# A change to a kernel

A Trainium2 kernel in raw Bass. Each change is traced through the code before it is run; then its result is given, and at the end why.

## The inputs

From the reference program:

~~~python
kernel_name = 'mk_gnn_ffn_d1_gnn_r64_0a989c'
~~~

The reference program's inputs, by name, type and shape:

~~~text
x: float32 [10000, 512]
src: int32 [5000]
dst: int32 [5000]
edge_attr_64: float32 [5000, 64]
L0_gnn_W1: float32 [1088, 512]
L0_gnn_b1: float32 [512]
L0_gnn_W2: float32 [512, 512]
L0_gnn_b2: float32 [512]
L0_gnn_W3: float32 [1024, 512]
L0_gnn_b3: float32 [512]
L0_gnn_W4: float32 [512, 512]
L0_gnn_b4: float32 [512]
L0_gnn_gamma: float32 [512]
L0_gnn_beta: float32 [512]
L0_ffn_W1: float32 [32, 512]
L0_ffn_b1: float32 [32]
L0_ffn_W2: float32 [32, 32]
L0_ffn_b2: float32 [32]
L0_ffn_W3: float32 [512, 32]
L0_ffn_b3: float32 [512]
~~~

## The kernel

This version passes the check below. Parts that the changes do not touch are left out, as marked.

~~~python
import concourse.bass as bass
from concourse import mybir
from contextlib import ExitStack
def gnn_ffn_kernel(
    nc: bass.Bass,
    x: bass.AP,
    src_cols: bass.AP,
    dst: bass.AP,
    dst_cols: bass.AP,
    edge_attr: bass.AP,
    W1: bass.AP,
    b1: bass.AP,
# ... lines 13 to 33 left out
):
# ... lines 35 to 40 left out
    N, D = x.shape
    E = dst.shape[0]
    DE = edge_attr.shape[1]
    H = F_b1.shape[0]
    P = 125
    S = 4
    R = P * S
    KD = D // 128
    KF = 2 * KD + 1
    NE = E // R
# ... lines 51 to 53 left out
    EXP_MAX = 4.0e8
    SPLIT = 112
    HIGH = 2.0 ** 32
    DT = 1.0 / (N - 1)
    G = 4
# ... lines 59 to 66 left out
    with ctx:
# ... lines 68 to 73 left out
        banks = [psum(f"bank{i}") for i in range(8)]
# ... lines 75 to 99 left out
        row_cols = sb("row_cols", [128, 7, KD])
        rule = sb("rule", [KV, NQ])
        fb3 = sb("fb3", [128, KD])
        fb1 = sb("fb1", [128, 1])
        fb2 = sb("fb2", [128, 1])
        fW2 = sb("fW2", [128, 128])
        blocks = sb("blocks", [128, 128])
        groups_before = sb("groups_before", [128, 128])
        M_T = sb("M_T", [H, H])
        M_half = sb("M_half", [128, 128])
        M_full = sb("M_full", [128, 128])
        M_six = sb("M_six", [128, 128])
        M_one = sb("M_one", [128, 128])
        slope = sb("slope", [128, 1])
        bias_half = sb("bias_half", [128, 1])
        bias_full = sb("bias_full", [128, 1])
# ... lines 116 to 118 left out
        y0b3 = sb("y0b3", [128, KD, 2])
# ... lines 120 to 174 left out
        earlier = sb("earlier", [P, P])
# ... lines 176 to 215 left out
        node_staging = sb_in(staged_nodes)("node_staging", [128, 2, KD, D])
# ... lines 217 to 229 left out
        fW1T = sb("fW1T", [128, KD, 128])
        fW3 = sb("fW3", [128, KD, 128])
# ... lines 232 to 257 left out
        for name in (
# ... lines 259 to 262 left out
            "n_staged1 n_staged n_hi n_lo x_in x_in1 x_in2 x_in3 agg_in agg_in1 xs_done xv_done ln_var ln_rstd xf_done "
# ... lines 264 to 266 left out
            "o_set  o_mat_up o_mats o_slope_up o_slope y0_stat y0_guess y0_newton y0_made y0T_up y0T "
# ... lines 268 to 270 left out
            "o_consts_in o_mats_in o_b3_in o_rule_in row_steps row_sides row_newton row0_sum pre_ln pre_newton "
# ... lines 272 to 308 left out
        O_EARLY = 2 + 3 * G + 1
        O_MATS = 2 * G + 3
        O_RULE = 3 * G
        O_SET = 5 + G + G * (G - 1) // 2
# ... lines 313 to 315 left out
        LAST = (4, 5, 0, 1)
# ... lines 317 to 365 left out
        def _(sp):
# ... lines 367 to 378 left out
            for to, of in (
# ... lines 380 to 384 left out
            ):
                sp.dma_start(to, of, allow_slow_non_contiguous=True).then_inc(s["smalls_in"], 16)
# ... lines 387 to 395 left out
            sp.wait_ge(s["o_set"], 5)
            for to, of in (
                [(fb3[:, :], F_b3.rearrange("(k p) -> p k", p=128)), (rule[:, :], node_rule), (row_x[:, :], x[0:1, :])]
                + [(fb1[H * g:H * (g + 1), :], F_b1.rearrange("(h a) -> h a", a=1)) for g in range(G)]
                + [(fb2[H * g:H * (g + 1), :], F_b2.rearrange("(h a) -> h a", a=1)) for g in range(G)]
                + [(fW2[H * g:H * (g + 1), H * g:H * (g + 1)], F_W2T) for g in range(G)]
            ):
                sp.dma_start(to, of, allow_slow_non_contiguous=True).then_inc(s["o_consts_in"], 16)
# ... lines 404 to 435 left out
            for n in range(2):
                sp.dma_start(node_staging[:, n, :, :], node_pieces[n][0]).then_inc(s[("n_staged", "n_staged1")[n]], 16)
            sp.wait_ge(s["layer_up"], 2 * KD * (NE - 1) + KD)
            for g in range(G):
                sp.dma_start(fW1T[:, :, H * g:H * (g + 1)], F_W1T.rearrange("(k p) h -> p k h", p=128),
                             allow_slow_non_contiguous=True).then_inc(s["o_mats_in"], 16)
                sp.dma_start(fW3[:, :, H * g:H * (g + 1)], F_W3.rearrange("(k p) h -> p k h", p=128),
                             allow_slow_non_contiguous=True).then_inc(s["o_mats_in"], 16)
            for part in range(3):
                sp.dma_start(steps_in[H * part:H * (part + 1), :], F_W3T).then_inc(s["o_mats_in"], 16)
# ... lines 446 to 465 left out
            sp.wait_ge(s["row_steps"], 8)
# ... lines 467 to 470 left out
            for g in range(G):
                cols = slice(g * T, (g + 1) * T)
                for to, of, rows_of in ((0, 0, NQ), (NQ, H, KV - H), (NQ + KV - H, NQ, H - NQ - (KV - H))):
                    sp.dma_start(ruleT[H * g + to:H * g + to + rows_of, :], time_rule[of:of + rows_of, cols]).then_inc(s["o_rule_in"], 16)
            sp.wait_ge(s["row_steps"], 18)
# ... lines 476 to 480 left out
            for to, of in enumerate((3, 4, 1, 1, 2)):
                sp.dma_start(steps_in[3 * H + to:3 * H + to + 1, :], b3_parts(of)).then_inc(s["y0_row"], 16)
# ... lines 483 to 527 left out
        def _(pool):
# ... lines 529 to 540 left out
            nc.gpsimd.memset(blocks[:, :], 0.0).then_inc(s["o_set"], 1)
            nc.gpsimd.memset(groups_before[:, :], 0.0).then_inc(s["o_set"], 1)
            nc.gpsimd.memset(fW2[:, :], 0.0).then_inc(s["o_set"], 1)
            nc.gpsimd.memset(V[:, :], 0.0).then_inc(s["o_set"], 1)
            nc.gpsimd.memset(hq[:, :], 0.0).then_inc(s["o_set"], 1)
            pool.wait_ge(s["o_set"], 5)
# ... lines 547 to 572 left out
            def scatter(i, q, first=False, last=False):
# ... lines 574 to 576 left out
                nc.gpsimd.indirect_dma_start(
                    message_sums[:, :], bass.IndirectOffsetOnAxis(ap=(sum_row_last if last else sum_row_i)[:, q:q + 1], axis=0),
                    zsum[0:P, q, :], None, compute_op=ALU.add,
# ... lines 580 to 601 left out
            o_set = 5
            for g in range(G):
                pool.wait_ge(s["o_set"], o_set)
                nc.gpsimd.memset(blocks[H * g:H * (g + 1), H * g:H * (g + 1)], 1.0).then_inc(s["o_set"], 1)
                o_set += 1
                for later in range(g + 1, G):
                    pool.wait_ge(s["o_set"], o_set)
# ... lines 609 to 611 left out
                    ).then_inc(s["o_set"], 1)
                    o_set += 1
            pool.wait_ge(s["o_set"], O_SET)
# ... lines 615 to 622 left out
            def nodes(j, b):
                for q in range(S):
                    n = S * j + q
                    at_x, at_y = has_x(j, q, 6), has(j, q, -5)
                    if at_x or at_y:
# ... lines 628 to 634 left out
                        nc.gpsimd.tensor_scalar(var_eps[:, q, at], mv[:, q, at, 1], EPS, 1.0, ALU.add, ALU.mult).then_inc(s["ln_var"], 1)
# ... lines 636 to 644 left out
                    if has(j, q, -6):
# ... lines 646 to 652 left out
                        nc.gpsimd.tensor_tensor(ob[:, c, w, :], ob[:, c, w, :], yb[:, w, :], ALU.add).then_inc(s["yx_done"], 1)
                    if has(j, q, 2):
# ... lines 655 to 659 left out
                        nc.gpsimd.tensor_tensor(xnb[:, c, w, :], xraw[:, c, w, :], b4_bc[:, :], ALU.add).then_inc(s["xnb_done"], 1)
            run_nodes(pool, nodes)
        @block.scalar
        def _(act):
            def split_high(n, to, of):
                nc.scalar.activation(to, of, ACT.Copy).then_inc(s["split_hi"], 1)
# ... lines 666 to 677 left out
            def rows_rstd(i):
# ... lines 679 to 681 left out
                nc.scalar.activation(e_rstd[:, :], e_lnv[:, :], ACT.Exp, scale=-0.5).then_inc(s["ln_guess"], 1)
# ... lines 683 to 685 left out
            def rows_norm(i, part):
                act.wait_ge(s["newton"], 6 * (i + 1))
                for a in (2 * part, 2 * part + 1):
                    nc.scalar.activation(rows[:, a, :], rows[:, a, :], ACT.Identity, bias=e_shift[:, a:a + 1],
                                         scale=e_rstd[:, a:a + 1]).then_inc(s["rows_normed"], 1)
# ... lines 691 to 710 left out
            def factor(n, m):
                r = tmp[:, m % 2, 0:R]
                act.wait_ge(s["exp_done"], n + 1)
                nc.scalar.activation(r, r, ACT.Square, bias=high_col[:, :], scale=HIGH).then_inc(s["sq_done"], 1)
                act.wait_ge(s["sq_done"], n + 1)
                nc.scalar.activation(r, r, ACT.Ln, bias=half_col[:, :], scale=0.5 / HIGH ** 2).then_inc(s["log_done"], 1)
                act.wait_ge(s["log_done"], n + 1)
                nc.scalar.activation(r, r, ACT.Exp, scale=-1.0).then_inc(s["r_done"], 1)
            def high(n, m, to):
                act.wait_ge(s["m_done"], n + 1)
                nc.scalar.activation(to[:, m, :], tmp[:, 4 + m % 2, 0:R], ACT.Copy).then_inc(s["hi_done"], 1)
# ... lines 722 to 790 left out
            def row_guess(n, at):
                act.wait_ge(s["row_steps"], n)
                nc.scalar.activation(row_s[:, at, 0:1], row_mv[:, at, 1:2], ACT.Ln, bias=eps_col[0:1, :]).then_inc(s["row_steps"], 1)
                act.wait_ge(s["row_steps"], n + 1)
                nc.scalar.activation(row_s[:, at, 1:2], row_s[:, at, 0:1], ACT.Exp, scale=-0.5).then_inc(s["row_steps"], 1)
            def update_weights(n):
                act.wait_ge(s[("n_staged", "n_staged1")[n]], 16)
                nc.scalar.activation(node_pieces[n][1], node_staging[:, n, :, :], ACT.Copy).then_inc(s["n_hi"], 1)
# ... lines 799 to 811 left out
            z_high(NE - 1, 0, at=LAST[0])
            z_high(NE - 1, 1, at=LAST[1])
            for q in range(2, S):
                z_high(NE - 1, q, at=LAST[q])
                sums_out(NE - 1, q - 2, at=LAST[q - 2])
            for q in range(S - 2, S):
                sums_out(NE - 1, q, at=LAST[q])
            act.wait_ge(s["row_steps"], 11)
            nc.scalar.activation(row_cols[:, 3, :], row_cols[:, 2, :], ACT.Exp).then_inc(s["row_steps"], 1)
            act.wait_ge(s["row_steps"], 14)
            nc.scalar.activation(row_cols[:, 5, :], row_cols[:, 4, :], ACT.Ln, bias=two_col[:, :]).then_inc(s["row_steps"], 1)
            act.wait_ge(s["row_steps"], 15)
            nc.scalar.activation(row_cols[:, 5, :], row_cols[:, 5, :], ACT.Exp, scale=-1.0).then_inc(s["row_steps"], 1)
            act.wait_ge(s["o_mats_in"], 16 * O_MATS)
# ... lines 826 to 831 left out
            nc.scalar.activation(rstd[:, :, 0], shift[:, :, 0], ACT.Exp, scale=-0.5).then_inc(s["pre_ln"], 1)
            row_guess(21, 1)
            act.wait_ge(s["pre_newton"], 6)
            for q in range(S):
                nc.scalar.activation(xraw[:, 0, q, :], xraw[:, 0, q, :], ACT.Identity, bias=shift[:, q, 0:1],
                                     scale=rstd[:, q, 0:1]).then_inc(s["xn_done"], 1)
# ... lines 838 to 840 left out
            nc.scalar.activation(y0_s[:, 1:2], y0_s[:, 0:1], ACT.Exp, scale=-0.5).then_inc(s["y0_guess"], 1)
            act.wait_ge(s["o_consts_in"], 16 * O_EARLY)
# ... lines 843 to 848 left out
            def picard(it):
                act.wait_ge(s["q_a"], it + 1)
                nc.scalar.activation(gq[:, :], banks[0][0:H, 0:NQ], ACT.Tanh, bias=fb1[0:H, :]).then_inc(s["q_g"], 1)
# ... lines 852 to 860 left out
            act.wait_ge(s["o_slope"], 3)
            for n in range(len(STAGES) + STAGE_LAG):
                if n < len(STAGES):
                    st, c = STAGES[n]
                    bias = (fb1, bias_half, bias_half, bias_full)[st]
# ... lines 866 to 899 left out
            def nodes(j, b):
                for q in range(S):
# ... lines 902 to 910 left out
                    if has(j, q, 0):
                        act.wait_ge(s["ne_done"], n + 1)
                        nc.scalar.activation(mish[:, k, :], mish[:, k, :], ACT.Square, bias=high_col[:, :],
                                             scale=HIGH).then_inc(s["nq_done"], 1)
                        act.wait_ge(s["nq_done"], n + 1)
                        nc.scalar.activation(mish[:, k, :], mish[:, k, :], ACT.Ln, bias=half_col[:, :],
                                             scale=0.5 / HIGH ** 2).then_inc(s["nl_done"], 1)
                        act.wait_ge(s["nl_done"], n + 1)
                        nc.scalar.activation(mish[:, k, :], mish[:, k, :], ACT.Exp, scale=-1.0).then_inc(s["nr_done"], 1)
                    if has_x(j, q, 5):
# ... lines 921 to 923 left out
                        nc.scalar.activation(xraw[:, c, w, :], xraw[:, c, w, :], ACT.Identity, bias=shift[:, f, 0:1],
                                             scale=rstd[:, f, 0:1]).then_inc(s["xn_done"], 1)
# ... lines 926 to 930 left out
                    if has(j, q, -6):
                        m, w, f = n - 6, (q - 6) % S, (q + 3) % S
                        act.wait_ge(s["yf_done"], m + 1)
                        nc.scalar.activation(yb[:, w, :], yb[:, w, :], ACT.Identity, bias=shift[:, f, 1:2],
                                             scale=rstd[:, f, 1:2]).then_inc(s["yn_done"], 1)
# ... lines 936 to 943 left out
        def _(dve):
# ... lines 945 to 958 left out
            def refine(small, var, chain, count):
                v, r, sq = small
                nc.vector.tensor_scalar(v, var, EPS, None, ALU.add).then_inc(s[chain], 1)
# ... lines 962 to 965 left out
                nc.vector.tensor_scalar(sq, sq, -0.5, 1.5, ALU.mult, ALU.add).then_inc(s[chain], 1)
# ... lines 967 to 1004 left out
            def message2(i, m):
# ... lines 1006 to 1009 left out
                nc.vector.scalar_tensor_tensor(w, banks[m][:, 0:R], b2_col[:, m:m + 1], r, ALU.add,
# ... lines 1011 to 1013 left out
                nc.vector.scalar_tensor_tensor(v, banks[m][:, 0:R], b2_col[:, m:m + 1], w, ALU.add,
                                               ALU.subtract).then_inc(s["m_done"], 1)
            def low(n, m, high, to):
                dve.wait_ge(s["hi_done"], n + 1)
                nc.vector.tensor_tensor(to[:, m, :], tmp[:, 4 + m % 2, 0:R], high[:, m, :].bitcast(f32),
# ... lines 1019 to 1041 left out
            def window(i, z=True, t=True, first=False):
                n = 2 * KD * i + KD - 1
                for q in range(S):
                    if z:
                        z_low(i - 1, q)
# ... lines 1047 to 1049 left out
                    if z and q:
                        row0_add(i - 1, q - 1, first and q == 1)
# ... lines 1052 to 1055 left out
            def layer2(i, z=True, t=True, ahead=True):
# ... lines 1057 to 1061 left out
                for m in range(KD):
# ... lines 1063 to 1065 left out
                    if z and m == 0:
                        row0_add(i - 1, S - 1)
# ... lines 1068 to 1085 left out
            def sum_rows(i):
# ... lines 1087 to 1090 left out
                nc.vector.tensor_reduce(n_earlier[:, :], same_earlier, AX.X, ALU.add).then_inc(s["seg"], 1)
                nc.vector.tensor_scalar(to_spare[:, :], dcol_f[:, :], -1.0, spare_row[:, :], ALU.mult, ALU.add).then_inc(s["seg"], 1)
# ... lines 1093 to 1097 left out
            def sum_rows_out(i):
                if not (isinstance(i, int) and i == 0):
                    dve.wait_ge(s["scattered"], 16 * S * i)
                nc.vector.tensor_tensor(sum_row_i[:, :], sum_row[:, :], dcol_f[:, :], ALU.add).then_inc(s["sumrow_made"], 1)
            def row0_add(i, q, first=False):
                if first:
                    dve.wait_ge(s["table_filled"], 16 * FILLS)
                dve.wait_ge(s["c_out"], S * i + q + 1)
                if not first:
                    wait_apart(dve, s["row0_sum"], S * i + q)
                nc.vector.tensor_tensor(b3_bc[96:P + 1, :], b3_bc[96:P + 1, :], zsum[96:P + 1, q, :], ALU.add).then_inc(s["row0_sum"], 1)
            def z_low(i, q, at=None):
                dve.wait_ge(s["z_hi"], S * i + q + 1)
                bank = banks[4 + q % 2 if at is None else at]
                nc.vector.tensor_tensor(zl[:, q % 2, :], bank[0:P, :], zh[:, q % 2, :].bitcast(f32),
                                        ALU.subtract).then_inc(s["z_lo"], 1)
            for part in range(S):
                rows_stats(0, part)
            rows_aggregate(0)
            rows_factors(0)
            rows_norm(0, 0)
            rows_norm(0, 1)
            for g in range(NT):
                group(0, g, first=True)
                if g == 1:
                    edge_weights(0)
            edge_weights(1)
            dve.wait_ge(s["bias_rows"], 2)
            attr_weights()
            edge_weights(3)
            edge_weights(4)
            layer1(0, seg=False, first=True)
            window(0, z=False)
            layer2(0, z=False)
            layer1(1)
            window(1, first=True)
            layer2(1)
            with dve.Fori(2, NE - 2) as i:
                layer1(i)
                window(i)
                layer2(i)
            layer1(NE - 2)
            window(NE - 2)
            layer2(NE - 2, ahead=False)
            def row_wait(n):
                dve.wait_ge(s["row_steps"], n)
            def update_weights(n):
                _, hi, lo = node_pieces[n]
                dve.wait_ge(s["n_hi"], n + 1)
                nc.vector.tensor_tensor(lo, node_staging[:, n, :, :], hi.bitcast(f32), ALU.subtract).then_inc(s["n_lo"], 1)
            layer1(NE - 1, ahead=False)
            z_low(NE - 2, 0)
            sum_rows_out(NE - 2)
            low(2 * KD * (NE - 1) + KD - 1, KD - 1, h1h, h1l)
            dve.wait_ge(s["o_consts_in"], 16 * O_EARLY)
            nc.vector.bn_stats(row_st[:, 0, :], row_x[:, :]).then_inc(s["row_steps"], 1)
            row_wait(1)
            nc.vector.bn_aggr(row_mv[:, 0, :], row_st[:, 0, :]).then_inc(s["row_steps"], 1)
            z_low(NE - 2, 1)
            row0_add(NE - 2, 0)
            update_weights(0)
            z_low(NE - 2, 2)
            row0_add(NE - 2, 1)
            row_wait(4)
            refine((row_s[:, 0, 2:3], row_s[:, 0, 1:2], row_s[:, 0, 3:4]), row_mv[:, 0, 1:2], "row_newton", 0)
            nc.vector.tensor_scalar(row_norm[:, :], row_x[:, :], row_mv[:, 0, 0:1], row_s[:, 0, 1:2],
                                    ALU.subtract, ALU.mult).then_inc(s["row_steps"], 1)
            z_low(NE - 2, 3)
            row0_add(NE - 2, 2)
            update_weights(1)
            row_wait(5)
            nc.vector.tensor_tensor(row_norm_b4[:, :], row_norm[:, :], b4_bc[0:1, :], ALU.add).then_inc(s["row_sides"], 1)
            n0 = 2 * KD * (NE - 1) + KD
            message2(NE - 1, 0)
            row0_add(NE - 2, S - 1)
            row_wait(6)
            nc.vector.tensor_copy(row_cols[:, 0, :], banks[6][:, 0:KD]).then_inc(s["row_steps"], 1)
            nc.vector.tensor_tensor(row_x_beta[:, :], row_x[:, :], beta_bc[0:1, :], ALU.add).then_inc(s["row_sides"], 1)
            message2(NE - 1, 1)
            low(n0, 0, msgh, msgl)
            shared(NE - 1)
            message2(NE - 1, 2)
            low(n0 + 1, 1, msgh, msgl)
            message2(NE - 1, 3)
            low(n0 + 2, 2, msgh, msgl)
# ... lines 1183 to 1202 stand in the diff
                z_low(NE - 1, q, LAST[q])
# ... lines 1204 to 1209 stand in the diff
            nc.vector.tensor_scalar(row_cols[:, 3, :], row_cols[:, 3, :], EXP_MAX, None, ALU.min).then_inc(s["row_steps"], 1)
            row_wait(13)
            nc.vector.scalar_tensor_tensor(row_cols[:, 4, :], row_cols[:, 3, :], 2.0, row_cols[:, 3, :], ALU.add,
                                           ALU.mult).then_inc(s["row_steps"], 1)
            row_wait(14)
            nc.vector.tensor_tensor(row_cols[:, 6, :], row_cols[:, 2, :], row_cols[:, 4, :], ALU.mult).then_inc(s["row_sides"], 1)
# ... lines 1216 to 1221 stand in the diff
                    nc.vector.bn_stats(stats[:, q, 0, :], xraw[:, 0, q, :]).then_inc(s["xs_done"], 1)
            dve.wait_ge(s["xs_done"], S)
            for q in range(S):
                nc.vector.bn_aggr(mv[:, q, 0, :], stats[:, q, 0, :]).then_inc(s["xv_done"], 1)
            nc.vector.memset(zeros[:, :], 0.0).then_inc(s["sums_set"], 1)
            nc.vector.memset(Pex[:, 0:1], 0.0).then_inc(s["sums_set"], 1)
            nc.vector.memset(y0b3_wide[:, :, :], 0.0).then_inc(s["y0_wide"], 1)
            wide = y0b3_wide[:, :, :].rearrange("p k (g c) -> p k g c", c=H)
            dve.wait_ge(s["y0_wide"], 1)
            nc.vector.tensor_copy(wide[:, :, :, NQ + 1], fb3[:, :].unsqueeze(2).to_broadcast([128, KD, G])).then_inc(s["y0_wide"], 1)
            dve.wait_ge(s["pre_ln"], 2)
            refine((var_eps[:, :, 0], rstd[:, :, 0], shift[:, :, 0]), mv[:, :, 0, 1], "pre_newton", 0)
            nc.vector.scalar_tensor_tensor(shift[:, :, 0], mv[:, :, 0, 0], -1.0, rstd[:, :, 0], ALU.mult,
                                           ALU.mult).then_inc(s["pre_newton"], 1)
            row_wait(18)
            nc.vector.tensor_tensor(row_y[:, :], banks[3][0:1, :], row_norm_b4[:, :], ALU.add).then_inc(s["row_steps"], 1)
            row_wait(19)
            nc.vector.bn_stats(row_st[:, 1, :], row_y[:, :]).then_inc(s["row_steps"], 1)
            row_wait(20)
            nc.vector.bn_aggr(row_mv[:, 1, :], row_st[:, 1, :]).then_inc(s["row_steps"], 1)
            row_wait(23)
            refine((row_s[:, 1, 2:3], row_s[:, 1, 1:2], row_s[:, 1, 3:4]), row_mv[:, 1, 1:2], "row_newton", 5)
            nc.vector.tensor_scalar(row_y[:, :], row_y[:, :], row_mv[:, 1, 0:1], row_s[:, 1, 1:2],
                                    ALU.subtract, ALU.mult).then_inc(s["row_steps"], 1)
            row_wait(24)
            nc.vector.tensor_tensor(row_y[:, :], row_y[:, :], gamma_bc[0:1, :], ALU.mult).then_inc(s["row_steps"], 1)
            row_wait(25)
            nc.vector.tensor_tensor(y0_x1[:, :], row_y[:, :], row_x_beta[:, :], ALU.add).then_inc(s["y0_stat"], 1)
            dve.wait_ge(s["y0_stat"], 1)
            nc.vector.bn_stats(y0_st[:, :], y0_x1[:, :]).then_inc(s["y0_stat"], 1)
            dve.wait_ge(s["y0_stat"], 2)
            nc.vector.bn_aggr(y0_mv[:, :], y0_st[:, :]).then_inc(s["y0_stat"], 1)
            dve.wait_ge(s["y0_stat"], 3)
            dve.wait_ge(s["y0_guess"], 2)
            refine((y0_s[:, 2:3], y0_s[:, 1:2], y0_s[:, 3:4]), y0_mv[:, 1:2], "y0_newton", 0)
            nc.vector.tensor_scalar(y0[:, :], y0_x1[:, :], y0_mv[:, 0:1], y0_s[:, 1:2],
                                    ALU.subtract, ALU.mult).then_inc(s["y0_made"], 1)
            dve.wait_ge(s["y0_made"], 1)
            nc.vector.tensor_tensor(y0_beta[:, :], y0[:, :], beta_bc[0:1, :], ALU.add).then_inc(s["y0_made"], 1)
            dve.wait_ge(s["y0T_up"], 1)
            nc.vector.tensor_copy(y0b3[:, :, 0], banks[2][:, 0:KD]).then_inc(s["y0T"], 1)
            dve.wait_ge(s["y0_wide"], 2)
            nc.vector.tensor_copy(wide[:, :, :, NQ], banks[2][:, 0:KD].unsqueeze(2).to_broadcast([128, KD, G])).then_inc(s["y0_wide"], 1)
            dve.wait_ge(s["a_up"], 2)
            nc.vector.tensor_copy(a0[:, :], banks[3][:, 0:1]).then_inc(s["a_made"], 1)
            nc.vector.tensor_copy(V[H:KV, :], banks[4][H:KV, 0:H]).then_inc(s["V_made"], 1)
            four = [v[:, :].rearrange("p (g c) -> p g c", g=G) for v in (V_const, V_guess, V_minus, blocks)]
            def parts_low():
                dve.wait_ge(s["rhs_hi"], 2)
                nc.vector.tensor_tensor(steps_rhs[2 * H:3 * H, :], steps_in[2 * H:3 * H, :],
                                        steps_rhs[2 * H:3 * H, :].bitcast(f32), ALU.subtract).then_inc(s["rhs_lo"], 1)
                nc.vector.tensor_tensor(b3_parts(2).bitcast(f32r), b3_parts(0), b3_parts(1), ALU.subtract).then_inc(s["rhs_lo"], 1)
                dve.wait_ge(s["rhs_hi"], 3)
                nc.vector.tensor_tensor(b3_parts(4).bitcast(f32r), y0_beta[:, :], b3_parts(3), ALU.subtract).then_inc(s["rhs_lo"], 1)
            def x_low(c, w, count):
                dve.wait_ge(s["xt_hi"], count)
                cols = slice(w * P, (w + 1) * P)
                nc.vector.tensor_tensor(xTl[c][:, :, cols], turned_of(4), xTh[c][:, :, cols].bitcast(f32),
                                        ALU.subtract).then_inc(s["xt_lo"], 1)
            def picard(it):
                dve.wait_ge(s["q_v"], it + 1)
                nc.vector.tensor_copy(V[0:NQ, :], banks[2][0:NQ, 0:H]).then_inc(s["V_made"], 1)
            for it in range(S):
                picard(it)
                x_low(0, it, it + 1)
                if it == 0:
                    dve.wait_ge(s["wide_up"], 1)
                    nc.vector.tensor_tensor(four[0], banks[6][:, 0:H].unsqueeze(1).to_broadcast([128, G, H]), four[3],
                                            ALU.mult).then_inc(s["V_wide"], 1)
                    parts_low()
            with dve.Fori(S, PICARD) as it:
                picard(it)
            dve.wait_ge(s["wide_up"], 2)
# ... lines 1295 to 1299 left out
            nc.vector.tensor_tensor(V_guess[:, :], V_guess[:, :], V_const[:, :], ALU.add).then_inc(s["V_wide"], 1)
# ... lines 1301 to 1303 left out
            def running_sum(c):
# ... lines 1305 to 1309 left out
                nc.vector.tensor_tensor_scan(Pex[:, 1 + c * C:1 + (c + 1) * C], zeros[:, :], Ssum[:, c, :],
                                             Pex[:, c * C:c * C + 1], ALU.add, ALU.add).then_inc(s["scan_done"], 1)
            for n in range(NC, len(STAGES) + SUM_LAG):
                if n < len(STAGES):
# ... lines 1314 to 1318 left out
                    nc.vector.tensor_tensor(zst[:, n % 2, :], banks[n % 4][:, 0:C], A_guess[:, c * C:(c + 1) * C],
                                            ALU.add).then_inc(s["st_zs"], 1)
                for m in ((n - SUM_LAG,) if n > NC else range(n - SUM_LAG + 1)):
# ... lines 1322 to 1328 left out
                    elif st < 3:
                        op = nc.vector.scalar_tensor_tensor(S_c, h, 2.0, S_c, ALU.mult, ALU.add)
                    else:
                        op = nc.vector.tensor_tensor(S_c, h, S_c, ALU.add)
# ... lines 1333 to 1336 left out
            def offsets():
# ... lines 1338 to 1340 left out
                nc.vector.tensor_scalar(Pex[:, 0:T], Pex[:, 0:T], off[:, :], DT / 6, ALU.add, ALU.mult).then_inc(s["pg_made"], 1)
# ... lines 1342 to 1345 left out
            def checked_steps():
# ... lines 1347 to 1355 left out
                with dve.If(checked == 0):
                    nc.vector.memset(seq_P[:, :], 0.0).then_inc(s["sq_sum"], 1)
                    nc.vector.tensor_tensor(seq_a[:, :], a0[0:H, :], fb1[0:H, :], ALU.add).then_inc(s["sq_set"], 1)
                    dve.wait_ge(s["sq_set"], 1)
                    dve.wait_ge(s["sq_sum"], 1)
                    with dve.Fori(0, N // C) as b:
                        wait_apart(dve, s["sq_in"], 16 * (b + 1))
                        with dve.Fori(0, C) as i:
                            t = b * C + i
                            nc.vector.tensor_scalar(seq_blk[:, bass.ds(i, 1)], seq_P[:, :], DT / 6, None, ALU.mult).then_inc(s["sq_blk"], 1)
                            nc.vector.tensor_scalar(seq_bias[:, 0:1], seq_t[:, bass.ds(i, 1)], slope[0:H, :], seq_a[:, :],
                                                    ALU.mult, ALU.add).then_inc(s["sq_blk"], 1)
                            dve.wait_ge(s["sq_blk"], 3 * t + 2)
                            nc.vector.tensor_scalar(seq_bias[:, 1:2], slope[0:H, :], DT / 2, seq_bias[:, 0:1],
                                                    ALU.mult, ALU.add).then_inc(s["sq_blk"], 1)
                            nc.vector.tensor_scalar(seq_bias[:, 2:3], slope[0:H, :], DT, seq_bias[:, 0:1],
                                                    ALU.mult, ALU.add).then_inc(s["sq_bias"], 1)
                            dve.wait_ge(s["sq_h"], 4 * t + 4)
                            nc.vector.tensor_tensor(seq_S[:, 0:1], seq_h[:, 1:2], seq_h[:, 2:3], ALU.add).then_inc(s["sq_set"], 1)
                            dve.wait_ge(s["sq_set"], 3 * t + 2)
                            nc.vector.scalar_tensor_tensor(seq_S[:, 1:2], seq_S[:, 0:1], 2.0, seq_h[:, 0:1],
                                                           ALU.mult, ALU.add).then_inc(s["sq_set"], 1)
                            dve.wait_ge(s["sq_set"], 3 * t + 3)
                            nc.vector.tensor_tensor(seq_S[:, 2:3], seq_S[:, 1:2], seq_h[:, 3:4], ALU.add).then_inc(s["sq_set"], 1)
                            dve.wait_ge(s["sq_set"], 3 * t + 4)
                            nc.vector.tensor_tensor(seq_P[:, :], seq_P[:, :], seq_S[:, 2:3], ALU.add).then_inc(s["sq_sum"], 1)
                            dve.wait_ge(s["sq_sum"], t + 2)
            def nodes(j, b):
                for q in range(S):
# ... lines 1385 to 1403 left out
                    if has(j, q, -5):
# ... lines 1405 to 1410 left out
                        nc.vector.tensor_tensor(yb[:, w, :], banks[5 + w % 2][0:P, :], xnb[:, c, w, :], ALU.add).then_inc(s["y_added"], 1)
# ... lines 1412 to 1420 left out
                    if has(j, q, -7):
# ... lines 1422 to 1425 left out
                        nc.vector.tensor_tensor(ob[:, c, w, :], banks[7][0:P, :], ob[:, c, w, :], ALU.add).then_inc(s["o_added"], 1)
# ... lines 1427 to 1436 left out
        def _(pe):
            def product(to, chunks, signal):
                passes = [(l[a], r[b]) for l, r in chunks for a, b in ((0, 0), (0, 1), (1, 0))]
                for m, (l, r) in enumerate(passes):
                    op = nc.tensor.matmul(to, l, r, start=(m == 0), stop=(m == len(passes) - 1))
                op.then_inc(signal, 1)
            def turn(to, of, signal=None):
                op = nc.tensor.transpose(to, of, ident[0:P, 0:P])
                if signal is not None:
                    op.then_inc(signal, 1)
            def group(i, g, first=False):
# ... lines 1448 to 1459 left out
                for k in range(KD):
                    of = rows[:, g, k * 128:(k + 1) * 128] if g < 2 * S else attr[:, k, :]
                    to = bank[:, k * 128:k * 128 + P] if g < 2 * S else bank[:, k * P:(k + 1) * P]
                    turn(to, of, s["groups_up"] if k == KD - 1 else None)
            def layer1(i, first=False):
                pe.wait_ge(s["group_lo"], NT * (i + 1))
                if first:
                    pe.wait_ge(s["split_lo"], PIECE_LO[2])
                for m in range(KD):
                    cols = slice(m * 128, (m + 1) * 128)
                    if not first:
                        pe.wait_ge(s["m_done"], 2 * KD * i + m - 3)
                    passes = [(l[:, k, cols], r[:, k, :]) for k in range(2 * KD) for l, r in ((W1h, fTh), (W1h, fTl), (W1l, fTh))]
                    passes += [(W1h[:, 2 * KD, cols], fTh[:, 2 * KD, :]),
                               (W1l[0:BIAS_LO + 1, 2 * KD, cols], fTl[0:BIAS_LO + 1, 2 * KD, :])]
                    for n, (l, r) in enumerate(passes):
                        op = nc.tensor.matmul(banks[m][:, 0:R], l, r, start=(n == 0), stop=(n == len(passes) - 1))
                    op.then_inc(s["layer_up"], 1)
            def layer2_part(i, m):
                cols = slice(m * 128, (m + 1) * 128)
                pe.wait_ge(s["m_done"], 2 * KD * i + KD + m - 3)
                product(banks[m][:, 0:R],
                        [((W2h[:, k, cols], W2l[:, k, cols]), (h1h[:, k, :], h1l[:, k, :])) for k in range(KD)],
                        s["layer_up"])
            def messages(i, q, first=False):
                n = S * i + q
                cols = slice(q * P, (q + 1) * P)
                if not (first and q < 2):
                    pe.wait_ge(s["c_out"], n - 1)
                product(banks[4 + q % 2][0:P, :],
                        [((msgh[:, k, cols], msgl[:, k, cols]), (W3h[:, k, :], W3l[:, k, :])) for k in range(KD)],
                        s["z_up"])
            def combine(i, q, at=None):
                pe.wait_ge(s["z_lo"], S * i + q + 1)
                pe.wait_ge(s["same_made"], (S + 1) * (i + 1))
                bank = banks[4 + q % 2 if at is None else at][0:P + 1, :]
                nc.tensor.matmul(bank, same[:, q, :], zh[:, q % 2, :], start=True, stop=False)
                nc.tensor.matmul(bank, same[:, q, :], zl[:, q % 2, :], start=False, stop=True).then_inc(s["c_up"], 1)
            def window(i, z=True, t=True, first=False):
                if z:
                    pe.wait_ge(s["lo_done"], 2 * KD * i)
                for q in range(S):
                    if z:
                        messages(i - 1, q, first)
                        if q:
                            combine(i - 1, q - 1)
                    if t:
                        group(i + 1, 2 * q)
                        group(i + 1, 2 * q + 1)
            def layer2(i, z=True, t=True):
                pe.wait_ge(s["lo_done"], 2 * KD * i + KD)
                for m in range(KD):
                    layer2_part(i, m)
                    if m == 0:
                        if t:
                            group(i + 1, 2 * S)
                        if z:
                            combine(i - 1, S - 1)
            pe.wait_ge(s["diag_made"], 3)
            for g in range(NT):
                group(0, g, first=True)
            layer1(0, first=True)
            window(0, z=False)
            pe.wait_ge(s["split_lo"], PIECE_LO[4])
            layer2(0, z=False)
            layer1(1)
            window(1, first=True)
            layer2(1)
            with pe.Fori(2, NE - 1) as i:
                layer1(i)
                window(i)
                layer2(i)
            def to_columns(of, one, bank, wait_for):
                pe.wait_ge(*wait_for)
                for k in range(KD):
                    op = nc.tensor.matmul(banks[bank][:, k:k + 1], of[:, k * 128:(k + 1) * 128], one, start=True, stop=True)
                op.then_inc(s["row_steps"], 1)
            layer1(NE - 1)
            window(NE - 1, t=False)
# ... lines 1539 to 1559 stand in the diff
                    if k == 0 and q < 2:
                        pe.wait_ge(s["c_out"], S * (NE - 2) + 3 + q)
                    elif k == 0:
                        pe.wait_ge(s["m_done"], 2 * KD * NE - KD + q - 1)
                    cols = slice(q * P, (q + 1) * P)
                    for n, (l, r) in enumerate(((msgh, W3h), (msgh, W3l), (msgl, W3h))):
                        op = nc.tensor.matmul(banks[LAST[q]][0:P, :], l[:, k, cols], r[:, k, :], start=(k == 0 and n == 0),
# ... lines 1567 to 1576 stand in the diff
                op = nc.tensor.matmul(banks[3][0:1, :], row_cols[:, 6, k:k + 1], node_staging[:, 1, k, :],
                                      start=(k == 0), stop=(k == KD - 1))
            op.then_inc(s["row_steps"], 1)
            pe.wait_ge(s["y0_made"], 1)
            for k in range(KD):
                op = nc.tensor.matmul(banks[2][:, k:k + 1], y0[:, k * 128:(k + 1) * 128], one_col[0:1, :], start=True, stop=True)
            op.then_inc(s["y0T_up"], 1)
            pe.wait_ge(s["y0T"], 2)
            for k in range(KD):
                op = nc.tensor.matmul(banks[3][:, 0:1], fW1T[:, k, :], y0b3[:, k, 0:1], start=(k == 0), stop=(k == KD - 1))
            op.then_inc(s["a_up"], 1)
            for k in range(KD):
                op = nc.tensor.matmul(banks[4][H:KV, 0:H], y0b3[:, k, :], fW1T[:, k, 0:H], start=(k == 0), stop=(k == KD - 1))
            op.then_inc(s["a_up"], 1)
            pe.wait_ge(s["o_mats"], 5)
            pe.wait_ge(s["o_slope"], 3)
            def turn_tile(bank, of, done):
                for k in range(KD):
                    turn(banks[bank][:, k * 128:k * 128 + P], of[:, k * 128:(k + 1) * 128], s[done] if k == KD - 1 else None)
            def picard(it):
                wait_apart(pe, s["V_made"], it + 1)
                nc.tensor.matmul(banks[0][0:H, 0:NQ], V[0:KV, :], rule[:, :], start=True, stop=True).then_inc(s["q_a"], 1)
                wait_apart(pe, s["q_g"], it + 1)
                nc.tensor.matmul(banks[1][0:H, 0:G * NQ].rearrange("h (g c) -> h g c", g=G), fW2[0:H, 0:H],
                                 gq[:, :].unsqueeze(1).to_broadcast([H, G, NQ]), start=True, stop=True).then_inc(s["q_w"], 1)
                wait_apart(pe, s["q_h"], it + 1)
                nc.tensor.matmul(banks[2][0:NQ, 0:H], hq[:, 0:NQ], M_T[:, :], start=True, stop=True).then_inc(s["q_v"], 1)
            for it in range(S):
                picard(it)
                if it == 0:
                    pe.wait_ge(s["y0_wide"], 3)
                    for k in range(KD):
                        op = nc.tensor.matmul(banks[6][:, 0:H], y0b3_wide[:, k, :], fW1T[:, k, 0:H], start=(k == 0), stop=(k == KD - 1))
                    op.then_inc(s["wide_up"], 1)
                pe.wait_ge(s["xn_done"], it + 1)
                if it:
                    pe.wait_ge(s["xt_lo"], it)
                turn_tile(4, xraw[:, 0, it, :], "xt_up")
            with pe.Fori(S, PICARD) as it:
                picard(it)
            pe.wait_ge(s["V_wide"], 1)
            nc.tensor.matmul(banks[6][:, 0:H], hq[:, :], M_T[:, :], start=True, stop=True).then_inc(s["wide_up"], 1)
            pe.wait_ge(s["o_rule_in"], 16 * O_RULE)
            pe.wait_ge(s["V_wide"], 4)
            for c in range(NC):
                if c >= 4:
                    pe.wait_ge(s["ag_out"], c - 3)
                nc.tensor.matmul(banks[(5, 6, 7, 3)[c % 4]][:, 0:C], V_guess[:, :], ruleT[:, c * C:(c + 1) * C],
                                 start=True, stop=True).then_inc(s["ag_up"], 1)
            for n in range(len(STAGES) + STAGE_LAG):
                if NC <= n < len(STAGES):
                    st, c = STAGES[n]
                    pe.wait_ge(s["st_h"], n - NC + 1)
                    if n >= NC + 4:
                        pe.wait_ge(s["st_zs"], n - NC - 3)
                    elif n == NC:
                        pe.wait_ge(s["ag_out"], NC)
                    nc.tensor.matmul(banks[n % 4][:, 0:C], (M_full if st == 3 else M_half)[:, :], hst[:, c, :],
                                     start=True, stop=True).then_inc(s["st_z"], 1)
                if n >= STAGE_LAG:
                    m = n - STAGE_LAG
                    pe.wait_ge(s["st_g"], m + 1)
                    if m >= 3:
                        pe.wait_ge(s["st_h"], m - 2)
                    else:
                        pe.wait_ge(s["ag_out"], (1, 2, 3)[m] if m else NC)
                    nc.tensor.matmul(banks[5 + m % 3][:, 0:C], fW2[:, :], gst[:, m % 4, :], start=True,
                                     stop=True).then_inc(s["st_x"], 1)
            def offsets():
                pe.wait_ge(s["scan_done"], NC)
                pe.wait_ge(s["st_h"], len(STAGES))
                nc.tensor.matmul(banks[7][:, 0:1], groups_before[:, :], Pex[:, T:T + 1], start=True, stop=True).then_inc(s["of_up"], 1)
            def deviation(c):
# ... lines 1650 to 1654 left out
                nc.tensor.matmul(banks[5 + c % 3][:, 0:C], M_one[:, :], Pex[:, cols], start=True, stop=False)
                nc.tensor.matmul(banks[5 + c % 3][:, 0:C], V_minus[:, :], ruleT[:, cols], start=False, stop=True).then_inc(s["an_up"], 1)
            def checked_steps():
# ... lines 1658 to 1661 left out
                with pe.If(checked == 0):
                    with pe.Fori(0, N) as t:
                        wait_apart(pe, s["sq_sum"], t + 1)
                        for st in range(4):
                            if st == 0:
                                nc.tensor.matmul(banks[7][0:H, 0:1], M_six[0:H, 0:H], seq_P[:, :], start=True, stop=True).then_inc(s["sq_pre"], 1)
                            else:
                                wait_apart(pe, s["sq_h"], 4 * t + st)
                                nc.tensor.matmul(banks[7][0:H, 0:1], M_six[0:H, 0:H], seq_P[:, :], start=True, stop=False)
                                nc.tensor.matmul(banks[7][0:H, 0:1], (M_full if st == 3 else M_half)[0:H, 0:H],
# ... lines 1672 to 1777 left out
~~~

## The check

Each version is built for the chip and then run in the instruction-level simulator with its race detector on. The run must end, and the outputs must be finite and agree with the reference within bounds. A version can fail by a data race, a semaphore race, a deadlock, NaN or inf, wrong values, a read of memory that it has not written, or a refusal by the build. The simulator fills memory that was never written with NaN and refuses most reads of bytes that still belong to an earlier tile.

## Change 1, to the kernel above

~~~diff
--- before.py
+++ after.py
@@ -1183,20 +1183,6 @@
             low(n0 + 3, 3, msgh, msgl)
             sum_rows(NE - 1)
             nc.vector.tensor_tensor(sum_row_last[:, :], sum_row[:, :], dcol_f[:, :], ALU.add).then_inc(s["sumrow_made"], 1)
-            row_wait(8)
-            nc.vector.tensor_copy(row_cols[:, 1, :], banks[6][:, 8:8 + KD]).then_inc(s["row_steps"], 1)
-            dve.wait_ge(s["o_mat_up"], 1)
-            dve.wait_ge(s["o_set"], O_SET)
-            nc.vector.tensor_copy(M_T[:, :], banks[7][0:H, 0:H]).then_inc(s["o_mats"], 1)
-            for to, scale in ((M_half, DT / 2), (M_full, DT), (M_six, DT / 6), (M_one, 1.0)):
-                nc.vector.scalar_tensor_tensor(to[:, :], banks[7][:, 0:128], scale, blocks[:, :], ALU.mult,
-                                               ALU.mult).then_inc(s["o_mats"], 1)
-            dve.wait_ge(s["o_slope_up"], 1)
-            nc.vector.tensor_copy(slope[:, :], banks[7][:, 128:129]).then_inc(s["o_slope"], 1)
-            dve.wait_ge(s["o_slope"], 1)
-            nc.vector.tensor_scalar(bias_half[:, :], slope[:, :], DT / 2, fb1[:, :], ALU.mult, ALU.add).then_inc(s["o_slope"], 1)
-            nc.vector.tensor_scalar(bias_full[:, :], slope[:, :], DT, fb1[:, :], ALU.mult, ALU.add).then_inc(s["o_slope"], 1)
-            nc.vector.tensor_copy(y0b3[:, :, 1], fb3[:, :]).then_inc(s["y0T"], 1)
             z_low(NE - 1, 0, LAST[0])
             z_low(NE - 1, 1, LAST[1])
             for q in range(2, S):
@@ -1204,6 +1190,8 @@
                 row0_add(NE - 1, q - 2)
             for q in range(S - 2, S):
                 row0_add(NE - 1, q)
+            row_wait(8)
+            nc.vector.tensor_copy(row_cols[:, 1, :], banks[6][:, 8:8 + KD]).then_inc(s["row_steps"], 1)
             row_wait(10)
             nc.vector.tensor_tensor(row_cols[:, 2, :], banks[2][:, 0:KD], row_cols[:, 1, :], ALU.add).then_inc(s["row_steps"], 1)
             row_wait(12)
@@ -1216,6 +1204,18 @@
             row_wait(16)
             dve.wait_ge(s["row_sides"], 3)
             nc.vector.tensor_tensor(row_cols[:, 6, :], row_cols[:, 6, :], row_cols[:, 5, :], ALU.mult).then_inc(s["row_steps"], 1)
+            dve.wait_ge(s["o_slope_up"], 1)
+            dve.wait_ge(s["o_mat_up"], 1)
+            dve.wait_ge(s["o_set"], O_SET)
+            nc.vector.tensor_copy(M_T[:, :], banks[7][0:H, 0:H]).then_inc(s["o_mats"], 1)
+            for to, scale in ((M_half, DT / 2), (M_full, DT), (M_six, DT / 6), (M_one, 1.0)):
+                nc.vector.scalar_tensor_tensor(to[:, :], banks[7][:, 0:128], scale, blocks[:, :], ALU.mult,
+                                               ALU.mult).then_inc(s["o_mats"], 1)
+            nc.vector.tensor_copy(slope[:, :], banks[7][:, 128:129]).then_inc(s["o_slope"], 1)
+            dve.wait_ge(s["o_slope"], 1)
+            nc.vector.tensor_scalar(bias_half[:, :], slope[:, :], DT / 2, fb1[:, :], ALU.mult, ALU.add).then_inc(s["o_slope"], 1)
+            nc.vector.tensor_scalar(bias_full[:, :], slope[:, :], DT, fb1[:, :], ALU.mult, ALU.add).then_inc(s["o_slope"], 1)
+            nc.vector.tensor_copy(y0b3[:, :, 1], fb3[:, :]).then_inc(s["y0T"], 1)
             for h in range(2):
                 dve.wait_ge(s[X_IN[0][h]], 32)
                 for q in (2 * h, 2 * h + 1):
@@ -1539,21 +1539,6 @@
             pe.wait_ge(s["group_lo"], NT * NE)
             to_columns(row_norm, one_col[0:1, :], 6, (s["row_steps"], 5))
             layer2(NE - 1, t=False)
-            pe.wait_ge(s["o_mats_in"], 16 * O_MATS)
-            for k in range(KD):
-                op = nc.tensor.matmul(banks[7][:, 0:128], fW3[:, k, :], fW1T[:, k, :], start=(k == 0), stop=(k == KD - 1))
-            op.then_inc(s["o_mat_up"], 1)
-            pe.wait_ge(s["o_consts_in"], 16 * O_EARLY)
-            for k in range(KD):
-                op = nc.tensor.matmul(banks[7][:, 128:129], fW1T[:, k, :], fb3[:, k:k + 1], start=(k == 0), stop=(k == KD - 1))
-            op.then_inc(s["o_slope_up"], 1)
-            pe.wait_ge(s["row_steps"], 7)
-            pe.wait_ge(s["n_staged"], 16)
-            for m in range(KD):
-                for k in range(KD):
-                    op = nc.tensor.matmul(banks[6][:, 8 + m:9 + m], node_staging[:, 0, k, m * 128:(m + 1) * 128],
-                                          row_cols[:, 0, k:k + 1], start=(k == 0), stop=(k == KD - 1))
-            op.then_inc(s["row_steps"], 1)
             for k in range(KD):
                 pe.wait_ge(s["lo_done"], 2 * KD * NE - KD + k + 1)
                 for q in range(S):
@@ -1567,10 +1552,32 @@
                                               stop=(k == KD - 1 and n == 2))
                     if k == KD - 1:
                         op.then_inc(s["z_up"], 1)
-            for q in range(S):
-                combine(NE - 1, q, LAST[q])
+            pe.wait_ge(s["row_steps"], 7)
+            pe.wait_ge(s["n_staged"], 16)
+            def row_part(m):
+                for k in range(KD):
+                    op = nc.tensor.matmul(banks[6][:, 8 + m:9 + m], node_staging[:, 0, k, m * 128:(m + 1) * 128],
+                                          row_cols[:, 0, k:k + 1], start=(k == 0), stop=(k == KD - 1))
+                if m == KD - 1:
+                    op.then_inc(s["row_steps"], 1)
+            row_part(0)
+            row_part(1)
+            combine(NE - 1, 0, LAST[0])
+            row_part(2)
+            combine(NE - 1, 1, LAST[1])
+            row_part(3)
+            combine(NE - 1, 2, LAST[2])
+            combine(NE - 1, 3, LAST[3])
             pe.wait_ge(s["row0_sum"], S * NE)
             to_columns(b3_bc[96:P + 1, :], ident[96:P + 1, P:P + 1], 2, (s["row_steps"], 9))
+            pe.wait_ge(s["o_mats_in"], 16 * O_MATS)
+            for k in range(KD):
+                op = nc.tensor.matmul(banks[7][:, 0:128], fW3[:, k, :], fW1T[:, k, :], start=(k == 0), stop=(k == KD - 1))
+            op.then_inc(s["o_mat_up"], 1)
+            pe.wait_ge(s["o_consts_in"], 16 * O_EARLY)
+            for k in range(KD):
+                op = nc.tensor.matmul(banks[7][:, 128:129], fW1T[:, k, :], fb3[:, k:k + 1], start=(k == 0), stop=(k == KD - 1))
+            op.then_inc(s["o_slope_up"], 1)
             pe.wait_ge(s["row_steps"], 17)
             pe.wait_ge(s["n_staged1"], 16)
             for k in range(KD):
~~~

### Trace

1. Hunks in order.
 - DVE: the block `row_wait(8)`, `row_cols[:, 1, :]`, `M_T`, the four M matrices, `slope`, `bias_half`, `bias_full` and `y0b3[:, :, 1]` leaves its place before `z_low(NE - 1, 0, LAST[0])`. Banks 6 and 7; semaphores `row_steps`, `o_mats`, `o_slope`, `y0T`.
 - DVE: `row_wait(8)` and the bank 6 copy return after the last `row0_add`, before `row_wait(10)`.
 - DVE: the matrices and slope return after the row step that makes 17. `o_slope_up` is now waited for first.
 - PE: the bank 7 products and the bank 6 node products leave the place after `layer2(NE - 1, t=False)`.
 - PE: the node products return after the z products, as `row_part(m)`, interleaved with `combine`. The bank 7 products return after `to_columns(..., 2, ...)`, before the wait for 17.

2. Ledger of `row_steps`. 1 and 2 are DVE statistics, 3 and 4 ACT, 5 `row_norm`, 6 the PE `to_columns` into bank 6, 7 the DVE copy of `banks[6][:, 0:KD]`. 8 is PE, in `if m == KD - 1`. KD is 4: `row_part` is called with 0 to 3, and DVE makes four `message2` calls. One increment therefore comes, from `row_part(3)`. 9 is the moved DVE copy, 10 PE into bank 2, 11 DVE, 12 ACT, 13 and 14 DVE, 15 and 16 ACT, 17 DVE, 18 PE. Each waiter asks for the value just before its own increment, and each increment has one source. For 8 to precede 9, DVE waits with `row_wait(8)`. For 9 to precede 10, PE waits for 9. No wait can be met by a different increment.

3. Can PE stall before 8? The z products wait for `lo_done`, `c_out` and `m_done`. For k = 3, `lo_done` needs 2\*KD\*NE, which comes from `low(n0 + 3, 3, ...)`. On DVE that stands before every moved line and behind `row_wait(6)`, which PE supplied before `layer2`. The q = 2 and 3 waits on `m_done` are for +1 and +2, from `message2` 0 and 1. `row_steps` 7 lies before `message2(NE - 1, 1)`. `n_staged` comes from SP early. PE reaches `row_part(0)`.

4. Interleaving. After parts 0 and 1, `combine(NE - 1, 0, 4)` needs `z_lo` 4\*(NE-1)+1, from DVE `z_low(NE - 1, 0)`. DVE no longer waits for 8 before it, so this asks only for `z_hi`, which ACT makes after `z_up`. `z_low` 1 follows. `z_low` 2 needs `z_high` 2, and if that in turn waits for combine 0, PE gives it: between them stand only parts that wait for nothing. `row0_add(NE - 1, 0)` needs `c_out` from ACT `sums_out` 0, after `c_up` 0. Combine 3 needs `z_lo` 3, again free of `row_steps`. There is no cycle among these. DVE then meets `row_wait(8)`, issued by PE ahead of combine 2.

5. Is the interleaving sound for PSUM accumulation? The parts write bank 6, columns 8 to 11, each column a complete start/stop chain; combines write banks 4, 5, 0 and 1. The Trainium skill's page on PSUM says `first_mm` clears bits over one bank and the written quadrants, never the data. Columns finished earlier in bank 6 stay readable, and no open chain lies in that bank while a combine runs.

6. Bank 6 against other engines: the DVE read of columns 0:4 increments to 7 and PE waits for 7 before writing. The DVE read of 8:12 waits for 8, whose increment is attached to the final matmul. The TensorE page says matmuls complete in program order, so 8 covers parts 0 to 2. The next printed PE write of bank 6 is the `y0b3_wide` product, behind `y0_made`, long after that DVE copy.

7. Bank 2: `to_columns` writes it after `row0_sum` reaches S\*NE and `row_steps` 9. The last earlier reader is `message2(NE - 1, 2)`, which precedes `low(n0 + 2, ...)` and so the PE's `lo_done` wait. The DVE read at 10 precedes 11.

8. Bank 7. Earlier users were the transposed groups; `pe.wait_ge(s["group_lo"], NT * NE)` stays ahead. PE writes 0:128, increments `o_mat_up`, then writes column 128 and increments `o_slope_up`. Could DVE read bank 7 while PE still writes the slope? Now `dve.wait_ge(s["o_slope_up"], 1)` stands before the first read, so both writes are complete. This is tighter than before. The slope group's start does not erase columns 0:128. Next printed PE use of bank 7 is the `ruleT` product, behind `pe.wait_ge(s["o_mats"], 5)` and `pe.wait_ge(s["o_slope"], 3)`, both after the DVE reads of that bank.

9. Cycle over the late block? PE issues the bank 7 products once 9 and 10 are dealt with, needing `o_mats_in` 16\*11 and `o_consts_in`. The SP loads for `o_mats_in` are 4\*2 + 3 = 11, behind `layer_up` 2\*KD\*(NE-1)+KD, which is layer1 of NE-1. SP issues them before its wait for `row_steps` 8. DVE increments to 17 ahead of `o_slope_up`, so PE's wait for 17 does not hang on the matrices. 18 then follows. DVE reaches `row_wait(18)` after the matrices, which PE supplied before its wait for 17. ACT's waits for 11, 14 and 15 come after `sums_out`, with producers ahead of the late block.

10. Consumers of the moved results. `M_T` is read by PE in `picard`, behind `o_mats` 5: 1 + 4 increments, and the fifth implies all. `o_slope` 3 guards `bias_half` and `bias_full`; ACT waits the same. `slope` is read by DVE only behind `o_slope` 1. `y0b3[:, :, 1]` increments `y0T` first, then index 0 does; PE waits for 2. `blocks` is guarded by `O_SET`, still waited for. `fb1` and `fb3` are guarded by `o_consts_in`, waited for by DVE earlier.

11. What did 8 used to promise? SP has `sp.wait_ge(s["row_steps"], 8)`, followed by lines left out and the `ruleT` loads. Formerly 8 also meant that the reads of `fW3` and `fW1T` for bank 7 were over; now those reads come later. Does a load after 8 land on `fW3`? `fW1T` is read again by later products, so it cannot be reused there. For `fW3`, the printed declaration is a plain `sb`, and the address of `ruleT` is left out. The evident buffer that 8 frees is `node_staging[:, 0]`: PE's last read of it is in `row_part(3)`, and ACT's and DVE's reads precede 7. That use is still covered. An overlay of `fW3` cannot be shown from these lines.

12. Likewise 18: it still follows the bank 7 products in PE order, but no longer the DVE matrices. The printed SP work after it copies `b3_parts` rows into `steps_in`; DVE's moved lines touch neither. Other SP lines are left out. For the `xraw` loads, DVE still reads `X_IN` after the moved block, so an SP wait on these results would not close a loop.

13. Operands: the moved instructions have unchanged shapes, each DVE instruction with one PSUM tensor. `row_part` is a local name defined before use, and its `op` is the last k of m = 3. No memory is added.

14. Weighing: counts, cycles, banks and consumers close. The riskiest access is the later PE read of `fW3` beside SP loads released by `row_steps` 8, which only unseen placement could turn into a race; a hidden wait is a smaller doubt. Among the printed accesses the riskiest is DVE's read of bank 7, closed by `dve.wait_ge(s["o_slope_up"], 1)`. The forecast is a pass.

Verdict before the run: it passes the check (chance of passing: 77 in 100).

### Result

The version passed the check. It also gave the right result on a Trainium2 chip.

## Why change 1 passed

A near version failed with a data race:

~~~text
PsumBankConflict: PSUM bank conflict (core 0): DVE READ(bank7) and the earlier PE WRITE(bank7) both use PSUM bank 7, partitions 0-31, and nothing orders them: the earlier instruction is PE instruction #2472 and engine DVE is only synchronized with PE instructions through #2468.
Prior Instruction I-7143 :  PE Matmult out=[dt.float32@bank7_set+128:[[512, 128], [1, 1]]] in=[dt.float32@fb3_set+3:[[4, 128], [1, 1]], dt.float32@fW1T_set+384:[[512, 128], [1, 128]]] start_tensor_calc=False stop_tensor_calc=True tile_size=(128, 128) tile_position=(0, 0)  update:S[o_slope_up]++1
[cut]
~~~

From that version to this one:

~~~diff
--- before.py
+++ after.py
@@ -1205,4 +1205,5 @@
             dve.wait_ge(s["row_sides"], 3)
             nc.vector.tensor_tensor(row_cols[:, 6, :], row_cols[:, 6, :], row_cols[:, 5, :], ALU.mult).then_inc(s["row_steps"], 1)
+            dve.wait_ge(s["o_slope_up"], 1)
             dve.wait_ge(s["o_mat_up"], 1)
             dve.wait_ge(s["o_set"], O_SET)
@@ -1211,5 +1212,4 @@
                 nc.vector.scalar_tensor_tensor(to[:, :], banks[7][:, 0:128], scale, blocks[:, :], ALU.mult,
                                                ALU.mult).then_inc(s["o_mats"], 1)
-            dve.wait_ge(s["o_slope_up"], 1)
             nc.vector.tensor_copy(slope[:, :], banks[7][:, 128:129]).then_inc(s["o_slope"], 1)
             dve.wait_ge(s["o_slope"], 1)
~~~

The place where it could most easily have broken is bank 7. PE writes columns 0:128 and increments `o_mat_up`, then writes `banks[7][:, 128:129]` with four more matmuls and increments `o_slope_up`. DVE's first read there is the copy into `M_T`. The columns are disjoint but share a bank and partitions, which the message calls a conflict. The Trainium skill's PSUM page states the same rule per bank and quadrant, not per address.

The near version waited for `o_mat_up` alone before the `M_T` and M matrix reads. Its message says DVE is synchronized only through PE #2468, while #2472 writes `bank7_set+128` and updates `o_slope_up`. The four slope matmuls are #2469 to #2472. The message does not name the DVE reader; likely it is the `M_T` copy.

Here `dve.wait_ge(s["o_slope_up"], 1)` precedes every bank 7 read of the moved DVE block.

The kernel before the change also read after `o_mat_up`, but `row_wait(8)` came first. PE then issued increment 8 after the slope products, so it covered them. The change moved those products behind increment 8 and removed that cover.

The trace in hindsight. The forecast was right. Step 8 decided it, by asking whether DVE could read bank 7 while PE writes the slope.
Step 2, false: "Each waiter asks for the value just before its own increment". SP's printed waits for 8 and 18 lead to DMA loads that increment other semaphores, and `row_wait(5)` and DVE's `row_wait(14)` guard increments of `row_sides`.
Step 8, false: "This is tighter than before." Before, `row_wait(8)` already covered both products, since PE's increment 8 followed them; the new wait replaces lost cover.
Step 13, false: "each DVE instruction with one PSUM tensor". The two bias instructions and the `y0b3[:, :, 1]` copy have none.
Step 11 rested on left-out placement of `fW3` and `ruleT`, step 12 on left-out SP lines, and step 8's earlier users of bank 7 on unprinted bank choices. The pass settles the doubts about `fW3` and a hidden wait for this program under the checker; the chip run gave the right result.

To carry over. When PE products move behind a semaphore increment that used to follow them, list each reader of their PSUM bank that relied on that increment, and check that its remaining wait covers every write to the bank, other columns included.
